# A change to a kernel

A Trainium2 kernel in Tile for eight cores. Each change is traced through the code before it is run; then its result is given, and at the end why.

## The inputs

From the reference program:

~~~python
kernel_name = 'mk_adj_resnorm_d2_adj_128_e95858'
def setup_float32(seed: int = 0):
    np.random.seed(seed)
    _w = jnp.asarray
    def _rec_inputs():
        import jax
        import jax.numpy as jnp
        _gk = jax.random.key(0)
        x = -0.000929 + 1 * jax.random.normal(jax.random.fold_in(_gk, 1), (3327, 128), jnp.float32)
        _w = (1.0 + jnp.arange(3327, dtype=jnp.float32)) ** -0.5
        _w = _w / _w.mean()
        _pij = jnp.clip(0.00480914 * _w[:, None] * _w[None, :], 0.0, 1.0)
        _a = jax.random.uniform(jax.random.fold_in(_gk, 2), (3327, 3327)) < _pij
        _a = jnp.logical_or(_a, jnp.eye(3327, dtype=bool))
        _af = _a.astype(jnp.float32)
        adj = _af
        return x, adj
    x, adj = _rec_inputs()
    def _L0_gnn_setup():
        import jax, jax.numpy as jnp
        import numpy as np
        N = 8192
        D = 128
        EDGE_P = 0.005
        key = jax.random.key(0)
        kx, ka, kb = jax.random.split(key, 3)
        x = jax.random.normal(kx, (N, D), dtype=jnp.float32)
        adj = (jax.random.uniform(ka, (N, N)) < EDGE_P).astype(jnp.float32)
        adj = jnp.maximum(adj, jnp.eye(N, dtype=jnp.float32))
        beta = jax.random.uniform(kb, (1,), dtype=jnp.float32)
        return {'x': x, 'adj': adj, 'beta': beta}
    _L0_gnn_all = _L0_gnn_setup()
    _L0_gnn_in = {k: v for k, v in _L0_gnn_all.items() if k in ('beta', )}
    del _L0_gnn_all
    def _L1_gnn_setup():
        import jax, jax.numpy as jnp
        import numpy as np
        N = 1024
        D = 128
        H = 8
        key = jax.random.key(0)
        ks = jax.random.split(key, 7)
        s = (D * H) ** (-0.5)
        return {'x': jax.random.normal(ks[0], (N, D), dtype=jnp.float32), 'spatial_encoding': jax.random.normal(ks[1], (N, N), dtype=jnp.float32), 'edge_encoding': jax.random.normal(ks[2], (N, N), dtype=jnp.float32), 'Wq': jax.random.normal(ks[3], (D * H, D), dtype=jnp.float32) * s, 'Wk': jax.random.normal(ks[4], (D * H, D), dtype=jnp.float32) * s, 'Wv': jax.random.normal(ks[5], (D * H, D), dtype=jnp.float32) * s, 'Wo': jax.random.normal(ks[6], (D, D * H), dtype=jnp.float32) * s}
    _L1_gnn_all = _L1_gnn_setup()
    _L1_gnn_in = {k: v for k, v in _L1_gnn_all.items() if k in ('Wq', 'Wk', 'Wv', 'Wo', )}
    del _L1_gnn_all
    return {
        "x": x,
        "adj": adj,
        "L0_gnn_beta": _L0_gnn_in["beta"],
        "L1_gnn_Wq": _L1_gnn_in["Wq"],
        "L1_gnn_Wk": _L1_gnn_in["Wk"],
        "L1_gnn_Wv": _L1_gnn_in["Wv"],
        "L1_gnn_Wo": _L1_gnn_in["Wo"],
    }
def setup_inputs():
    return {k: jnp.asarray(v).astype(jnp.bfloat16) for k, v in setup_float32(0).items()}
~~~

## The kernel

This version passes the check below.

~~~python
import concourse.bass as bass
import concourse.tile as tile
from concourse import mybir
from concourse.masks import make_identity
from concourse.kernels.custom_comms.mesh import tile_mesh_allgather_device
N = 3327
NP = 3328
D = 128
H = 8
NT = 26
NBK = 7
BW = 480
WC = [60] * 6 + [56]
XW = NT * 60
HG = 4
GL = 417 * 128
PAD = 144
OTL = PAD + 53376
CH = 416
GROUPS = [list(range(8))]
BF = mybir.dt.bfloat16
F32 = mybir.dt.float32
ACTF = mybir.ActivationFunctionType
ALU = mybir.AluOpType
AX = mybir.AxisListType
PSUM = bass.MemoryType.PSUM
LR = 105
SAFE = 40.0
RT = [(0, 104), (104, 104), (208, 104), (312, 105)]
def input_shard_spec():
    return {}
def kernel(tc, ins, outs):
    nc = tc.nc
    x, adj, beta = ins["x"], ins["adj"], ins["L0_gnn_beta"]
    wq, wk, wv, wo = ins["L1_gnn_Wq"], ins["L1_gnn_Wk"], ins["L1_gnn_Wv"], ins["L1_gnn_Wo"]
    out = outs[0]
    scale = float(D) ** -0.5
    pid = nc.partition_id()
    r416 = pid * 416
    r56 = pid * 56
    row_first = (r416 + 3326) % 3327
    row_last = (r416 + 415) % 3327
    off = 128 - pid * 16
    qkv_d = [nc.dram_tensor(n, [H, GL], BF) for n in ("q_scr", "k_scr", "v_scr")]
    ot_d = nc.dram_tensor("o_scr", [H + 1, OTL], F32)
    shift_d = [nc.dram_tensor(f"shift{g}", [4, NP], BF) for g in range(HG)]
    e_in = [nc.dram_tensor(f"e_own{b}", [128, NT * w], BF) for b, w in enumerate(WC)]
    e_d = [nc.dram_tensor(f"e_all{b}", [8, 128, NT * w], BF) for b, w in enumerate(WC)]
    pools = []
    psum_pools = []
    def mkpool(name, bufs, **kw):
        p = tc.alloc_tile_pool(name=name, bufs=bufs, **kw)
        pools.append(p)
        return p
    persist = mkpool("persist", 1)
    lw = mkpool("lw", 1)
    epool = mkpool("epool", 2)
    qk = mkpool("qk", 2)
    ps_s = tc.alloc_tile_pool(name="ps_s", bufs=2, space=PSUM)
    ps_v = tc.alloc_tile_pool(name="ps_v", bufs=1, space=PSUM)
    pro = tc.alloc_tile_pool(name="pro", bufs=1)
    ident = persist.tile([128, 128], BF, name="ident")
    x1 = persist.tile([128, 4, D], F32, name="x1")
    woT = persist.tile([128, H, D], BF, name="woT")
    fin = persist.tile([128, 4, D], BF, name="fin")
    mhalf = persist.tile([128, 1], F32, name="mhalf")
    eps_l0 = persist.tile([128, 1], F32, name="eps_l0")
    x_nat = persist.tile([128, NT, D], BF, name="x_nat")
    xT = persist.tile([128, NP], BF, name="xT")
    nb = persist.tile([128, NP], F32, name="nb")
    xl = persist.tile([128, 4, D], BF, name="xl")
    xlT = persist.tile([128, 4, 128], BF, name="xlT")
    nl = persist.tile([128, 4], F32, name="nl")
    nl_bg = persist.tile([128, 4], F32, name="nl_bg")
    beta_bc = persist.tile([128, 1], F32, name="beta_bc")
    wT = [persist.tile([128, H, 128], BF, name=f"wT{i}") for i in range(3)]
    bnext = persist.tile([128, D], F32, name="bnext")
    bsend = persist.tile([128, D], F32, name="bsend")
    def load_rows(dst, src, t, eng):
        if t == 0:
            eng.dma_start(out=dst[0:1], in_=src[bass.ds(row_first, 1), :])
            eng.dma_start(out=dst[1:105], in_=src[bass.ds(r416, 104), :])
        elif t < 3:
            eng.dma_start(out=dst[0:105], in_=src[bass.ds(r416 + (104 * t - 1), 105), :])
        else:
            eng.dma_start(out=dst[0:104], in_=src[bass.ds(r416 + 311, 104), :])
            eng.dma_start(out=dst[104:105], in_=src[bass.ds(row_last, 1), :])
    deferred = [False]
    def later(f):
        if deferred[0]:
            return f
        f()
    def ln_a(h, nr):
        st = lw.tile([128, 6], F32, name="ln_st")
        mv = lw.tile([128, 2], F32, name="ln_mv", bufs=2)
        rs = lw.tile([128, 1], F32, name="ln_rs", bufs=2)
        nc.vector.bn_stats(out=st[:nr], in_=h)
        nc.vector.bn_aggr(out=mv[:nr], in_=st[:nr])
        nc.gpsimd.tensor_scalar(out=rs[:nr], in0=mv[:nr, 1:2], scalar1=1e-5, scalar2=None, op0=ALU.add)
        nc.gpsimd.tensor_tensor(out=rs[:nr], in0=rs[:nr], in1=mhalf[:nr], op=ALU.pow)
        return mv, rs
    def ln_b(h, nr, o, ln):
        nc.vector.tensor_scalar(out=o, in0=h, scalar1=ln[0][:nr, 0:1], scalar2=ln[1][:nr], op0=ALU.subtract, op1=ALU.mult)
    def big(name):
        return lw.tile([128, NP], BF, name=name, tag="big", bufs=3)
    def e_rows(b, dst, eng):
        if b < 6:
            eng.dma_start(out=dst[0:60], in_=adj[bass.ds(pid * 60 + BW * b, 60), :])
        else:
            eng.dma_start(out=dst[0:55], in_=adj[bass.ds(r56 + 2880, 55), :])
            eng.dma_start(out=dst[55:56], in_=adj[bass.ds((r56 + 2935) % 3327, 1), :])
    def e_load(b0):
        a = qk.tile([128, NP], BF, name="qT" if b0 == 0 else "kT") if b0 < 4 else big("adj_e") if b0 == 6 else pro.tile([128, NP], BF, name="xsq", tag="xsq")
        nc.gpsimd.memset(a[:, N:NP], 0.0)
        e_rows(b0, a[0:60, 0:N], nc.sync)
        if b0 < 6:
            e_rows(b0 + 1, a[60:120, 0:N], nc.sync)
        return a
    def stile(shape, dt):
        return ps_s.tile(shape, dt, name="s", tag="s")
    def l0_mask_a(adjt, nr, c0, w):
        md = lw.tile([128, CH], F32, name="madd", bufs=2)
        nc.gpsimd.tensor_scalar(out=md[:nr, 0:w], in0=adjt[:nr, c0:c0 + w], scalar1=1e9, scalar2=-1e9,
                                op0=ALU.mult, op1=ALU.add)
        return md
    def l0_mask_b(cs, md, nr, c0, w):
        nc.vector.scalar_tensor_tensor(out=cs[:nr, c0:c0 + w], in0=cs[:nr, c0:c0 + w], scalar=beta_bc[:nr],
                                       in1=md[:nr, 0:w], op0=ALU.mult, op1=ALU.add)
    def l0_softmax(st, nm=8, parts=1, mid=lambda: None):
        nr = st["nr"]
        mx = lw.tile([128, 1], F32, name="mx")
        nc.vector.tensor_reduce(out=mx[:nr], in_=st["mxs"][:nr, 0:nm], op=ALU.max, axis=AX.X, negate=True)
        pr = big("pr")
        nc.gpsimd.memset(pr[:, N:NP], 0.0)
        sm = lw.tile([128, 2], F32, name="sm")
        cuts = [0, N] if parts == 1 else [0, 13 * 128, N]
        for k in range(parts):
            c0, c1 = cuts[k], cuts[k + 1]
            nc.scalar.activation(out=pr[:nr, c0:c1], in_=st["cs"][:nr, c0:c1], func=ACTF.Exp, bias=mx[:nr], scale=1.0,
                                 accum_out=sm[:nr, k:k + 1])
        mid()
        if parts == 2:
            nc.vector.tensor_add(out=sm[:nr, 0:1], in0=sm[:nr, 0:1], in1=sm[:nr, 1:2])
        st["pr"], st["sm"] = pr, sm
        if parts == 2:
            st["prT"] = pro.tile([128, NT, 106], BF, name="prT")
        else:
            st["prT"] = lw.tile([128, NP], F32, name="cs")[:].bitcast(BF)[:, 0:NT * 106].rearrange("p (t n) -> p t n", n=106)
    def l0_tr(st, t0, n, mk):
        nr, n = st["nr"], min(n, NT - t0)
        p = mk([128, n, 128], BF)
        for k in range(n):
            nc.tensor.transpose(p[:, k, :nr], st["pr"][:nr, (t0 + k) * 128:(t0 + k + 1) * 128], ident[:nr, :nr])
        return later(lambda: nc.vector.tensor_copy(out=st["prT"][:, t0:t0 + n, :nr], in_=p[:, 0:n, :nr]))
    def l0_pv(st, t, mk, k0, k1):
        nr = st["nr"]
        if k0 == 0:
            st["po"] = mk([128, 128], F32)
        for k in range(k0, k1):
            nc.tensor.matmul(st["po"][:nr], st["prT"][:, k, :nr], x_nat[:, k, :], start=(k == 0), stop=(k == NT - 1))
    def l0_x(st, t):
        nr = st["nr"]
        rv = lw.tile([128, 1], F32, name="rv")
        nc.vector.reciprocal(out=rv[:nr], in_=st["sm"][:nr, 0:1])
        hh = lw.tile([128, D], F32, name="hh")
        nc.vector.scalar_tensor_tensor(out=hh[:nr], in0=st["po"][:nr], scalar=rv[:nr], in1=xl[:nr, t, :],
                                       op0=ALU.mult, op1=ALU.add)
        st["hh"] = hh
        st["ln"] = ln_a(hh[:nr], nr)
    def l0_y(st, t):
        nr = st["nr"]
        x1b = lw.tile([128, D], BF, name="x1b")
        ln_b(st["hh"][:nr], nr, x1b[:nr], st["ln"])
        ln_b(st["hh"][:nr], nr, x1[:nr, t, :], st["ln"])
        st["x1b"] = x1b
    def l0_x1t(st, mk):
        nr = st["nr"]
        p = mk([128, 128], BF)
        nc.tensor.transpose(p[:, :nr], st["x1b"][:nr], ident[:nr, :nr])
        st["x1T"] = lw.tile([128, 128], BF, name="x1T")
        return later(lambda: nc.vector.tensor_copy(out=st["x1T"][:, :nr], in_=p[:, :nr]))
    def l0_qkv(st, t, i, k, mk, use_act):
        nr, i0 = st["nr"], RT[t][0]
        q0 = 0 if t == 0 else 1
        p = mk([128, 512], F32)
        nc.tensor.matmul(p[:nr], st["x1T"][:, :nr], wT[i][:].rearrange("c h m -> c (h m)")[:, k * 512:(k + 1) * 512],
                         start=True, stop=True)
        def out():
            qs = lw.tile([128, 4, 128], BF, name="qs", bufs=5)
            o = qs[:nr].rearrange("p h m -> p (h m)")
            if use_act:
                nc.scalar.copy(out=o, in_=p[:nr])
            else:
                nc.vector.tensor_copy(out=o, in_=p[:nr])
            nc.sync.dma_start(out=qkv_d[i][4 * k:4 * k + 4, (i0 + q0) * 128:(i0 + nr) * 128].rearrange("h (i m) -> i h m", m=128),
                              in_=qs[q0:nr])
        return later(out)
    def e_make(b0, eng=nc.scalar):
        a = adj_e[b0]
        nbk = 2 if b0 < 6 else 1
        w = WC[b0]
        ech = pro.tile([128, 2 * XW], BF, name="ech", bufs=2)
        ev = ech[:, 0:nbk * NT * w].rearrange("p (b t c) -> p b t c", b=nbk, c=w)
        for t0 in range(0, NT, 8):
            n = min(8, NT - t0)
            tag = "av" if t0 % 16 == 0 else "misc"
            p = ps_v.tile([128, 8, 128], BF, name=tag, tag=tag)
            for k in range(n):
                nc.tensor.transpose(p[:, k, :nbk * w], a[:nbk * w, (t0 + k) * 128:(t0 + k + 1) * 128], ident[:nbk * w, :nbk * w])
            nc.scalar.activation(out=ev[:, :, t0:t0 + n, :].rearrange("p b t c -> p t b c"),
                                 in_=p[:, 0:n, 0:nbk * w].rearrange("p t (b c) -> p t b c", c=w), func=ACTF.Exp, scale=2.0)
        if eng is not None:
            e_put(b0, ech, eng)
        return ech
    def e_put(b0, ech, eng):
        w = WC[b0]
        for b in range(max(b0, 1), min(b0 + 2, NBK)):
            eng.dma_start(out=e_in[b][:, :], in_=ech[:, (b - b0) * NT * w:(b - b0 + 1) * NT * w])
    def e_gather(b):
        tile_mesh_allgather_device(tc, e_d[b][:, :, :], e_in[b][:, :], replica_groups=GROUPS)
    def e_fetch(b):
        e = epool.tile([128, 8 * XW], BF, name="E")
        w = WC[b]
        ev = e[:, 0:8 * NT * w]
        nc.sync.dma_start(out=ev.rearrange("p (r f) -> p r f", r=8), in_=e_d[b][:, :, :].rearrange("r p f -> p r f"))
        return ev.rearrange("p (r t c) -> p t r c", r=8, c=w)
    banks = {}
    def misc(shape, dt):
        if "main" not in banks:
            return ps_v.tile(shape, dt, name="misc", tag="misc")
        return banks["main"].tile(shape, dt, name="misc", tag="misc", offset=6 * 2048)
    def alloc_qk():
        qT = qk.tile([128, NP], BF, name="qT")
        kT = qk.tile([128, NP], BF, name="kT")
        vA = qk.tile([128, NT, 80], BF, name="vA")
        nc.gpsimd.memset(qT[:], 0.0)
        nc.gpsimd.memset(kT[:], 1.0)
        nc.gpsimd.memset(vA[:, :, 64:80], 0.0)
        return {"qT": qT, "kT": kT, "vA": vA}
    def memset_v(h):
        h["vT"] = big("vT")
        nc.gpsimd.memset(h["vT"][:, 0:N], 1.0)
        nc.gpsimd.memset(h["vT"][:, N:NP], 0.0)
    def load_qk(h, hg, engs):
        for i, tl in enumerate((h["qT"], h["kT"], h["vT"])):
            for j in range(4):
                d = hg * 4 + j
                eng = engs[3] if i == 2 and j == 3 else engs[i]
                eng.dma_start(out=tl[32 * j:32 * j + 8, 0:N], in_=qkv_d[i][:, bass.ds(off + d * N, N)])
    def build_v(h, t0, n, mk):
        n = min(n, NT - t0)
        p = mk([128, n, 128], BF)
        for k in range(n):
            nc.tensor.transpose(p[:, k, :], h["vT"][:, (t0 + k) * 128:(t0 + k + 1) * 128], ident[:])
        return later(lambda: nc.vector.tensor_copy(out=h["vA"][:, t0:t0 + n, 0:64].rearrange("p a (j c) -> p a j c", c=16),
                                                   in_=p[:, 0:n, :].rearrange("p a (j c) -> p a j c", c=32)[:, :, :, 0:16]))
    def l0_tasks(t):
        st = {"nr": LR}
        nr = st["nr"]
        def begin():
            st["cs"] = lw.tile([128, NP], F32, name="cs")
            st["mxs"] = lw.tile([128, 8], F32, name="mxs")
            st["adj"] = big("adj_bg")
            load_rows(st["adj"][:, 0:N], adj, t, nc.gpsimd if t == 1 else nc.sync)
        def chunk(c):
            c0, w = c * CH, min(CH, N - c * CH)
            def start():
                cs = st["cs"]
                nc.vector.tensor_scalar(out=cs[:nr, c0:c0 + w], in0=nb[:nr, c0:c0 + w], scalar1=nl_bg[:nr, t:t + 1],
                                        scalar2=1e-7, op0=ALU.mult, op1=ALU.add)
            def rcp(q0):
                cs, qw = st["cs"], min(104, w - q0)
                if q0 == 0:
                    st["md"] = l0_mask_a(st["adj"], nr, c0, w)
                nc.vector.reciprocal(out=cs[:nr, c0 + q0:c0 + q0 + qw], in_=cs[:nr, c0 + q0:c0 + q0 + qw])
            def mult():
                cs = st["cs"]
                p = misc([128, CH], F32)
                nc.tensor.matmul(p[:nr, 0:w], xlT[:, t, :nr], xT[:, c0:c0 + w], start=True, stop=True)
                return lambda: nc.vector.tensor_mul(out=cs[:nr, c0:c0 + w], in0=p[:nr, 0:w], in1=cs[:nr, c0:c0 + w])
            def mask():
                l0_mask_b(st["cs"], st["md"], nr, c0, w)
            def cmax():
                nc.vector.tensor_reduce(out=st["mxs"][:nr, c:c + 1], in_=st["cs"][:nr, c0:c0 + w], op=ALU.max, axis=AX.X)
            return ([(0.35, start)] + [(0.72, lambda q0=q0: rcp(q0)) for q0 in range(0, w, 104)] +
                    [(0.5, mult), (0.56, mask), (0.5, cmax)])
        tasks = [(0.1, begin)]
        for c in range(8):
            tasks += chunk(c)
        tasks += [(1.0, lambda: l0_softmax(st))]
        tasks += [(1.0, lambda t0=t0: l0_tr(st, t0, 4, misc)) for t0 in range(0, NT, 4)]
        tasks += [(0.5, lambda k0=k0: l0_pv(st, t, misc, k0, min(k0 + 4, NT))) for k0 in range(0, NT, 4)]
        tasks += [(0.9, lambda: l0_x(st, t)), (0.8, lambda: l0_y(st, t)), (1.0, lambda: l0_x1t(st, misc))]
        tasks += [(1.0, lambda i=i, k=k: l0_qkv(st, t, i, k, misc, False)) for k in range(2) for i in range(3)]
        return tasks
    def score_bound():
        mw = pro.tile([128, 2], F32, name="mw")
        for i in range(2):
            w2 = pro.tile([128, 8, D], BF, name="w2")
            rs = pro.tile([128, 8], F32, name="rs")
            nc.vector.tensor_mul(out=w2[:], in0=wn[i][:], in1=wn[i][:])
            nc.vector.tensor_reduce(out=rs[:], in_=w2[:], op=ALU.add, axis=AX.X)
            nc.vector.tensor_reduce(out=mw[:, i:i + 1], in_=rs[:], op=ALU.max, axis=AX.X)
        mwb = pro.tile([128, 2], BF, name="mwb")
        nc.vector.tensor_copy(out=mwb[:], in_=mw[:])
        p = misc([1, 2, 128], BF)
        for i in range(2):
            nc.tensor.transpose(p[:, i, :], mwb[:, i:i + 1], ident[:])
        mx2 = pro.tile([1, 2], F32, name="mx2")
        nc.vector.tensor_reduce(out=mx2[:], in_=p[:], op=ALU.max, axis=AX.X)
        fl = persist.tile([1, 1], mybir.dt.int32, name="flag")
        nc.vector.tensor_mul(out=mx2[:, 0:1], in0=mx2[:, 0:1], in1=mx2[:, 1:2])
        nc.vector.tensor_scalar(out=fl[:], in0=mx2[:, 0:1], scalar1=(SAFE / (H * D ** 0.5)) ** 2, scalar2=None, op0=ALU.is_gt)
        return fl
    def row_shift(h, hg):
        d0 = hg * 4
        def rows(n0):
            qn = lw.tile([128, 128], BF, name="f_q")
            for j in range(4):
                nc.sync.dma_start(out=qn[32 * j:32 * j + 8], in_=qkv_d[0][:, bass.ds(off + ((d0 + j) * N + n0), 128)])
            mxs = lw.tile([128, 4, 8], F32, name="f_mx")
            for c in range(8):
                w = min(CH, N - c * CH)
                a = lw.tile([128, CH], BF, name="f_adj")
                nc.sync.dma_start(out=a[:, 0:w], in_=adj[bass.ds(n0, 128), c * CH:c * CH + w])
                a2 = lw.tile([128, CH], F32, name="madd", bufs=2)
                nc.vector.tensor_scalar(out=a2[:, 0:w], in0=a[:, 0:w], scalar1=2.0, scalar2=None, op0=ALU.mult)
                for j in range(4):
                    p = misc([128, 512], F32)
                    nc.tensor.matmul(p[:, 0:w], qn[32 * j:32 * j + 8, :], h["kT"][32 * j:32 * j + 8, c * CH:c * CH + w],
                                     start=True, stop=True)
                    sc = lw.tile([128, CH], F32, name="madd", bufs=2)
                    nc.vector.scalar_tensor_tensor(out=sc[:, 0:w], in0=p[:, 0:w], scalar=scale, in1=a2[:, 0:w],
                                                   op0=ALU.mult, op1=ALU.add)
                    nc.vector.tensor_reduce(out=mxs[:, j, c:c + 1], in_=sc[:, 0:w], op=ALU.max, axis=AX.X)
            mx = lw.tile([128, 4], F32, name="f_m")
            nc.vector.tensor_reduce(out=mx[:], in_=mxs[:], op=ALU.max, axis=AX.X)
            mb = lw.tile([128, 4], BF, name="f_mb")
            nc.vector.tensor_scalar(out=mb[:], in0=mx[:], scalar1=-1.0 / scale, scalar2=None, op0=ALU.mult)
            p = misc([4, 128], BF)
            nc.tensor.transpose(p[:], mb[:], ident[:])
            mt = lw.tile([4, 128], BF, name="f_t")
            nc.vector.tensor_copy(out=mt[:], in_=p[:])
            nc.sync.dma_start(out=shift_d[hg][:, bass.ds(n0, 128)], in_=mt[:])
        with tc.If(flag != 0):
            with tc.For_i(0, 25 * 128, 128) as n0:
                rows(n0)
            rows(N - 128)
            for j in range(4):
                nc.sync.dma_start(out=h["qT"][32 * j + 8:32 * j + 9, 0:N], in_=shift_d[hg][j:j + 1, 0:N])
    prologue = tc.manual_schedule()
    prologue.__enter__()
    nc.scalar.preload_act_table_set("sqrt_and_others")
    nc.vector.memset(x_nat[:, NT - 1, :], 0.0)
    nc.vector.memset(xl[:], 0.0)
    ones_bf = pro.tile([128, 128], BF, name="ones_bf")
    nc.vector.memset(ones_bf[:], 1.0)
    nc.sync.dma_start(out=x_nat[:, 0:13, :], in_=x[0:1664, :].rearrange("(t p) c -> p t c", p=128))
    nc.scalar.dma_start(out=x_nat[:, 13:25, :], in_=x[1664:3200, :].rearrange("(t p) c -> p t c", p=128))
    nc.sync.dma_start(out=x_nat[0:127, 25, :], in_=x[3200:3327, :])
    load_rows(xl[:, 0, :], x, 0, nc.scalar)
    beta_sb = pro.tile([1, 1], BF, name="beta_sb")
    nc.scalar.dma_start(out=beta_sb[:], in_=beta[:].unsqueeze(0))
    make_identity(nc, ident[:])
    adj_e = {0: e_load(0)}
    adj_l0 = big("adj_l0")
    load_rows(adj_l0[:, 0:N], adj, 0, nc.scalar)
    nc.gpsimd.memset(mhalf[:], -0.5)
    nc.gpsimd.memset(eps_l0[:], 1e-7)
    half = persist.tile([128, 1], F32, name="half")
    nc.gpsimd.memset(half[:], 0.5)
    for t in range(1, 4):
        load_rows(xl[:, t, :], x, t, nc.gpsimd)
    adj_e[2] = e_load(2)
    wn = []
    for i, wsrc in enumerate((wq, wk, wv)):
        wt = pro.tile([128, 8, D], BF, name=f"w_nat{i}")
        nc.sync.dma_start(out=wt[:], in_=wsrc[:, :].rearrange("(b p) c -> p b c", p=128))
        wn.append(wt)
    wo_nat = pro.tile([128, 1024], BF, name="wo_nat")
    nc.sync.dma_start(out=wo_nat[:], in_=wo[:, :])
    md0 = epool.tile([128, 8 * XW], BF, name="E")[:, 0:2 * NP].bitcast(F32)
    for c0 in range(0, N, 3 * CH):
        w3 = min(3 * CH, N - c0)
        nc.gpsimd.tensor_scalar(out=md0[:LR, c0:c0 + w3], in0=adj_l0[:LR, c0:c0 + w3], scalar1=1e9, scalar2=-1e9,
                                op0=ALU.mult, op1=ALU.add)
    xsq = pro.tile([128, NP], BF, name="xsq", tag="xsq")
    for t0 in (0, 13):
        p = stile([128, 13, 128], BF)
        for k in range(13):
            nc.tensor.transpose(p[:, k, :], x_nat[:, t0 + k, :], ident[:])
        src = p[:].rearrange("p a b -> p (a b)")
        nc.vector.tensor_copy(out=xT[:, t0 * 128:(t0 + 13) * 128], in_=src)
        nc.scalar.activation(out=xsq[:, t0 * 128:(t0 + 13) * 128], in_=src, func=ACTF.Square)
    nl2 = persist.tile([128, 4], F32, name="nl2")
    sqj = pro.tile([128, 128], F32, name="sqj")
    def local_norms(t0, t1):
        for t in range(t0, t1):
            nc.scalar.activation(out=sqj[:], in_=xl[:, t, :], func=ACTF.Square, accum_out=nl2[:, t:t + 1])
    def local_pow(t0, t1):
        nc.gpsimd.tensor_tensor(out=nl[:, t0:t1], in0=nl2[:, t0:t1], in1=half[:].to_broadcast([128, t1 - t0]), op=ALU.pow)
    def local_t(t0, t1):
        p = misc([128, t1 - t0, 128], BF)
        for t in range(t0, t1):
            nc.tensor.transpose(p[:, t - t0, :], xl[:, t, :], ident[:])
        nc.vector.tensor_copy(out=xlT[:, t0:t1, :], in_=p[:])
    local_norms(0, 1)
    local_pow(0, 1)
    hd = alloc_qk()
    nc.gpsimd.memset(fin[:], 0.0)
    nc.gpsimd.memset(bnext[:], 0.0)
    nc.gpsimd.memset(bsend[:], 0.0)
    zpad = pro.tile([H + 1, PAD], F32, name="zpad")
    nc.gpsimd.memset(zpad[:], 1.0)
    nc.gpsimd.memset(zpad[0:H], 0.0)
    nc.gpsimd.dma_start(out=ot_d[:, 0:PAD], in_=zpad[:])
    nc.gpsimd.dma_start(out=ot_d[:, PAD + 16 * N:OTL], in_=zpad[:])
    local_t(0, 1)
    for c0 in range(0, NP, 1536):
        w = min(1536, NP - c0)
        p = stile([128, 3, 512], F32)
        for k in range(0, w, 512):
            ww = min(512, w - k)
            nc.tensor.matmul(p[:, k // 512, 0:ww], ones_bf[:], xsq[:, c0 + k:c0 + k + ww], start=True, stop=True)
        nc.scalar.activation(out=nb[:, c0:c0 + w], in_=p[:].rearrange("p a b -> p (a b)")[:, 0:w], func=ACTF.Sqrt)
    nc.scalar.preload_act_table_set("natural_log_exp_and_others")
    adj_e[4] = e_load(4)
    pb = misc([128, 1], F32)
    nc.tensor.matmul(pb[:], ones_bf[0:1, :], beta_sb[:], start=True, stop=True)
    nc.vector.tensor_copy(out=beta_bc[:], in_=pb[:])
    nr = LR
    cs0 = lw.tile([128, NP], F32, name="cs")
    st0 = {"nr": LR, "cs": cs0, "mxs": lw.tile([128, 8], F32, name="mxs")}
    for c0 in range(0, N, 3 * CH):
        w3 = min(3 * CH, N - c0)
        nc.scalar.activation(out=cs0[:nr, c0:c0 + w3], in_=nb[:nr, c0:c0 + w3], func=ACTF.Ln, scale=nl[:nr, 0:1], bias=eps_l0[:nr])
        nc.scalar.activation(out=cs0[:nr, c0:c0 + w3], in_=cs0[:nr, c0:c0 + w3], func=ACTF.Exp, scale=-1.0)
    def scores0(ci):
        c0 = ci * 3 * CH
        w3 = min(3 * CH, N - c0)
        p = stile([128, 3, 512], F32)
        for k in range(0, w3, CH):
            ww = min(CH, w3 - k)
            nc.tensor.matmul(p[:nr, k // CH, 0:ww], xlT[:, 0, :nr], xT[:, c0 + k:c0 + k + ww], start=True, stop=True)
        for k in range(0, w3, CH):
            ww = min(CH, w3 - k)
            nc.vector.scalar_tensor_tensor(out=cs0[:nr, c0 + k:c0 + k + ww], in0=p[:nr, k // CH, 0:ww], scalar=beta_bc[:nr],
                                           in1=cs0[:nr, c0 + k:c0 + k + ww], op0=ALU.mult, op1=ALU.mult)
        eng = nc.gpsimd if ci == 1 else nc.vector
        eng.tensor_tensor(out=cs0[:nr, c0:c0 + w3], in0=cs0[:nr, c0:c0 + w3], in1=md0[:nr, c0:c0 + w3], op=ALU.add)
    def max0(ci):
        c0 = ci * 3 * CH
        w3 = min(3 * CH, N - c0)
        nc.vector.tensor_reduce(out=st0["mxs"][:nr, ci:ci + 1], in_=cs0[:nr, c0:c0 + w3], op=ALU.max, axis=AX.X)
    scores0(0)
    scores0(1)
    max0(0)
    own0 = e_make(0)
    e0 = epool.tile([128, 8 * XW], BF, name="E")
    tile_mesh_allgather_device(tc, e0[:].rearrange("p (r f) -> p r f", r=8), own0[:, 0:XW], "R p f -> S p R f",
                               replica_groups=GROUPS)
    e_cur = e0[:].rearrange("p (r t c) -> p t r c", r=8, c=60)
    scores0(2)
    max0(2)
    max0(1)
    local_norms(1, 4)
    e_make(2)
    def weight_t(i, tag, copy):
        p = ps_v.tile([128, 8, 128], BF, name=tag, tag=tag)
        for b in range(8):
            nc.tensor.transpose(p[:, b, :], wn[i][:, b, :], ident[:])
        copy(out=wT[i][:].rearrange("c h m -> c m h"), in_=p[:].rearrange("c b (q h) -> c (b q) h", h=H))
    def mid0():
        weight_t(0, "misc", nc.vector.tensor_copy)
        weight_t(1, "av", nc.vector.tensor_copy)
    l0_softmax(st0, 3, 2, mid0)
    adj_e[6] = e_load(6)
    for t0 in (0, 13):
        l0_tr(st0, t0, 13, stile)
    weight_t(2, "misc", nc.scalar.copy)
    l0_pv(st0, 0, stile, 0, NT)
    own4 = e_make(4, None)
    memset_v(hd)
    l0_x(st0, 0)
    l0_y(st0, 0)
    l0_x1t(st0, stile)
    mks = [stile, stile, misc, lambda sh, dt: ps_v.tile(sh, dt, name="av", tag="av")]
    for i in range(3):
        for k in range(2):
            l0_qkv(st0, 0, i, k, mks[(2 * i + k) % 4], k == 0)
    own6 = e_make(6, None)
    load_qk(hd, 0, (nc.sync, nc.scalar, nc.gpsimd, nc.gpsimd))
    e_put(4, own4, nc.sync)
    e_put(6, own6, nc.sync)
    bg_first = l0_tasks(1)
    bg_first.pop(0)[1]()
    flag = nc.values_load(score_bound()[0:1, 0:1], min_val=0, max_val=1)
    row_shift(hd, 0)
    local_t(1, 4)
    local_pow(1, 4)
    p = misc([128, 8, 128], BF)
    for h in range(H):
        nc.tensor.transpose(p[:, h, :], wo_nat[:].rearrange("o (m h) -> o h m", h=H)[:, h, :], ident[:])
    nc.vector.tensor_copy(out=woT[:], in_=p[:])
    nc.vector.tensor_copy(out=nl_bg[:], in_=nl[:])
    e_gather(1)
    nc.gpsimd.dma_start(out=e_d[0][:, :, :].rearrange("r p f -> p r f"), in_=e0[:].rearrange("p (r f) -> p r f", r=8))
    heads = {0: hd}
    prologue.__exit__(None, None, None)
    pro.release()
    ps_v.release()
    ps_s.release()
    ps_m = mkpool("ps_m", 1, space=PSUM, reuse_waits="tile")
    banks["main"] = ps_m
    work = mkpool("work", 5, reuse_waits="tile")
    small = mkpool("small", 1, reuse_waits="tile")
    def finish_tasks(t):
        i0, nr = RT[t]
        st = {}
        def load():
            st["orow"] = big("orow")[:].bitcast(F32)[:, 0:(H + 1) * 128].rearrange("p (h m) -> p h m", m=128)
            nc.sync.dma_start(out=st["orow"][:nr],
                              in_=ot_d[:, bass.ds(PAD - off + i0 * 128, nr * 128)].rearrange("h (i m) -> i h m", m=128))
        def recip():
            st["rec"] = small.tile([128, 128], F32, name="rec")
            nc.vector.reciprocal(out=st["rec"][:nr], in_=st["orow"][:nr, H, :])
        def norm(h0):
            if h0 == 0:
                st["on"] = small.tile([128, H, 128], BF, name="on")
            nc.vector.tensor_mul(out=st["on"][:nr, h0:h0 + 4], in0=st["orow"][:nr, h0:h0 + 4, :],
                                 in1=st["rec"][:nr].unsqueeze(1).to_broadcast([nr, 4, 128]))
        def trans(h0):
            if h0 == 0:
                st["tr"] = misc([128, 8, 128], BF)
                st["oT"] = small.tile([128, H, 128], BF, name="oT")
            p = st["tr"]
            for h in range(h0, h0 + 4):
                nc.tensor.transpose(p[:, h, :nr], st["on"][:nr, h, :], ident[:nr, :nr])
            if h0:
                return later(lambda: nc.vector.tensor_copy(out=st["oT"][:, :, :nr], in_=p[:, :, :nr]))
        def proj(h0):
            if h0 == 0:
                st["py"] = misc([128, D], F32)
            py = st["py"]
            for h in range(h0, h0 + 4):
                nc.tensor.matmul(py[:nr], st["oT"][:, h, :nr], woT[:, h, :], start=(h == 0), stop=(h == H - 1))
            def add():
                hh = st["hh"] = small.tile([128, D], F32, name="hh2")
                if t == 0:
                    nc.vector.tensor_copy(out=bsend[0:1, :], in_=py[0:1])
                nc.vector.tensor_add(out=hh[:nr], in0=py[:nr], in1=x1[:nr, t, :])
                st["ln"] = ln_a(hh[:nr], nr)
            if h0:
                return later(add)
        def done():
            ln_b(st["hh"][:nr], nr, fin[:nr, t, :], st["ln"])
        def swap():
            bevery = big("bevery")[:].bitcast(F32)[:, 0:8 * D].rearrange("p (r c) -> p r c", r=8)
            tile_mesh_allgather_device(tc, bevery, bsend[:], "R p f -> S p R f", replica_groups=GROUPS)
            nc.gpsimd.dma_start(out=bnext[104:105, :], in_=bevery[0:1, bass.ds((pid + 1) % 8, 1), :])
        if t == 3:
            nc.vector.tensor_add(out=x1[:nr, 3, :], in0=x1[:nr, 3, :], in1=bnext[:nr])
        tasks = [(1.0, load), (0.87, recip), (0.6, lambda: norm(0)), (0.6, lambda: norm(4)), (0.5, lambda: trans(0)), (1.0, lambda: trans(4)), (0.5, lambda: proj(0)), (1.0, lambda: proj(4)), (0.4, done)]
        return tasks + [(0.3, swap)] if t == 0 else tasks
    def store_rows(ts):
        nt = len(ts)
        every = big("every")[:, 0:8 * nt * D]
        tile_mesh_allgather_device(tc, every.rearrange("p (r f) -> p r f", r=8),
                                   fin[:, ts[0]:ts[0] + nt, :].rearrange("p a b -> p (a b)"),
                                   "R p f -> S p R f", replica_groups=GROUPS)
        ev = every.rearrange("p (r t c) -> p r t c", r=8, c=D)
        o7 = out[0:2912, :].rearrange("(r i) o -> i r o", i=416)
        for k, t in enumerate(ts):
            i0, nr = RT[t]
            p0 = 1 if t == 0 else 0
            g0 = i0 + p0 - 1
            eng = nc.sync
            eng.dma_start(out=o7[g0:g0 + nr - p0], in_=ev[p0:nr, 0:7, k, :])
            nr7 = nr if t < 3 else 104
            (eng if nt > 1 else nc.scalar).dma_start(out=out[2912 + g0:2912 + g0 + nr7 - p0, :], in_=ev[p0:nr7, 7, k, :])
    paired = []
    for t0 in range(0, 24, 3):
        for j in range(4):
            paired.append([(t0 + q, (j + q) % 4) for q in range(3)])
    paired += [[(24, 0), (24, 1), (24, 2)], [(25, 0), (25, 1), (25, 2)], [(24, 3), (25, 3)]]
    order = [(t, j) for t in range(NT) for j in range(4)]
    alone = [[], []]
    for k in range(2):
        c = 0
        while c < len(order):
            n = (4, 3)[(len(alone[k]) + k) % 2]
            alone[k].append(order[c:c + n])
            c += n
    NPAIR = len(order)
    NG = len(paired)
    def marks(groups):
        seq = [p for g in groups for p in g]
        heads_at = [[i for i, p in enumerate(seq) if p[1] == j] for j in range(4)]
        return [(i == heads_at[p[1]][0], i == heads_at[p[1]][-1]) for i, p in enumerate(seq)]
    marks_of = {id(g): marks(g) for g in (paired, alone[0], alone[1])}
    units = [(hg, b) for hg in range(HG) for b in range(NBK)]
    pend = []
    def emit_av(item, av):
        hg, b, pr, pairs, base, mk = item
        vA = heads[hg]["vA"]
        for k, (t, j) in enumerate(pairs):
            nc.tensor.matmul(av[32 * j:32 * j + 32, 0:8 * WC[b]], vA[:, t, 16 * j:16 * j + 32], pr[:, k, :],
                             start=mk[base + k][0], stop=mk[base + k][1])
        if base + len(pairs) == NPAIR:
            osb = small.tile([128, BW], F32, name="osb", bufs=2)
            nw = min(BW, N - b * BW)
            nc.vector.tensor_copy(out=osb[:, 0:nw], in_=av[:, 0:nw])
            for j in range(4):
                c0 = PAD + (hg * 4 + j) * N + b * BW
                eng = nc.sync if j % 2 else nc.scalar if (hg, b) == (HG - 1, NBK - 1) else nc.gpsimd
                eng.dma_start(out=ot_d[:, c0:c0 + nw], in_=osb[32 * j:32 * j + 9, 0:nw])
    deferred[0] = True
    with tc.manual_schedule(engines={mybir.EngineType.PE, mybir.EngineType.DVE}):
        held = []
        purse, rest = [0.0, 0.0], [0]
        def side(tasks, steps):
            purse[:] = [0.0, sum(c for c, _ in tasks) / steps]
            return tasks
        def run(tasks):
            purse[0] += purse[1]
            rest[0] -= 1
            if held:
                held.pop()()
                rest[0] = 1 if last else 2
            elif rest[0] > 0:
                pass
            elif tasks and purse[0] >= tasks[0][0]:
                c, task = tasks.pop(0)
                purse[0] -= c
                r = task()
                if r:
                    held.append(r)
        bg = []
        av, turn = None, 0
        for ui, (hg, b) in enumerate(units):
            w = 8 * WC[b]
            if b == 0:
                fl = finish_tasks(hg - 1) if hg > 0 else []
                if hg == 3:
                    bg = side([(1.5, lambda: None)] + fl + [(1.0, lambda: store_rows([0, 1, 2]))], 30)
                else:
                    bg = side([(1.5, lambda: None)] + fl + (l0_tasks(hg + 1) if hg else bg_first), 6 * NG - 4)
            e_next = None
            if hg == 0 and b + 2 < NBK:
                e_gather(b + 2)
            h = heads[hg]
            last = hg + 1 < HG and b == NBK - 1
            base = gi = phase = 0
            groups = paired if bg or held or last else alone[turn]
            for pairs in groups:
                if gi == 2 and ui + 1 < len(units):
                    e_next = e_fetch(units[ui + 1][1])
                n = len(pairs)
                nbank, off_b = (3, 3) if groups is paired else (4 - turn, 4)
                s = ps_m.tile([128, nbank, 512], F32, name=f"score{turn}_{off_b}", offset=off_b * 2048 * turn)
                turn = 1 - turn
                for k, (t, j) in enumerate(pairs):
                    nc.tensor.matmul(s[:, k, 0:w], h["kT"][32 * j:32 * j + 9, t * 128:(t + 1) * 128],
                                     h["qT"][32 * j:32 * j + 9, b * BW:b * BW + w], start=True, stop=True)
                if gi == 1:
                    while pend and pend[0][:2] != (hg, b):
                        emit_av(pend.pop(0), av)
                    if ui == 0:
                        deferred[0] = False
                        for t0 in range(0, NT, 8):
                            build_v(hd, t0, 8, misc if t0 % 16 else
                                    lambda sh, dt: ps_m.tile(sh, dt, name="av", tag="av", offset=7 * 2048))
                        deferred[0] = True
                elif gi % 2 == 1:
                    if gi == 3:
                        av = ps_m.tile([128, 512], F32, name="av", tag="av", offset=7 * 2048)
                    while len(pend) > 1:
                        emit_av(pend.pop(0), av)
                pe = work.tile([128, 4, BW], BF, name="pe", bufs=3)
                nc.scalar.activation(out=pe[:, 0:n, 0:w], in_=s[:, 0:n, 0:w], func=ACTF.Exp, scale=scale)
                pm = work.tile([128, 4, BW], BF, name="pm")
                k0 = 0
                while k0 < n:
                    t = pairs[k0][0]
                    same = [k for k in range(k0, n) if pairs[k][0] == t]
                    if len(same) > 1 or k0 == n - 1:
                        k1 = k0 + len(same)
                        ev = e_cur[:, t].unsqueeze(1).to_broadcast([128, k1 - k0, 8, w // 8])
                    else:
                        k1 = k0 + 1
                        while k1 < n and pairs[k1][0] == pairs[k1 - 1][0] + 1:
                            k1 += 1
                        k1 = n if k1 == n and n > 2 and groups is paired or k1 == n and pairs[-1][0] - t == n - 1 - k0 else k0 + 1
                        ev = e_cur[:, t:t + k1 - k0]
                    def cut(tl):
                        return tl[:, k0:k1, 0:w].rearrange("p t (r c) -> p t r c", r=8)
                    nc.vector.tensor_mul(out=cut(pm), in0=cut(pe), in1=ev)
                    k0 = k1
                pend.append((hg, b, pm[:, :, 0:w], pairs, base, marks_of[id(groups)]))
                base += n
                gi += 1
                run(bg)
                if last and phase == 0 and not bg and not held:
                    heads[hg + 1] = alloc_qk()
                    memset_v(heads[hg + 1])
                    load_qk(heads[hg + 1], hg + 1, (nc.sync, nc.gpsimd, nc.sync, nc.gpsimd))
                    phase = gi
                elif last and phase and gi == phase + 7:
                    row_shift(heads[hg + 1], hg + 1)
                    bg = side([(0.5, lambda t0=t0: build_v(heads[units[ui + 1][0]], t0, 4, misc)) for t0 in range(0, NT, 4)],
                              NG - gi - 4)
            if last:
                assert phase and gi > phase + 14 and not bg and not held, (gi, phase, len(bg))
            e_cur = e_next
        while pend:
            emit_av(pend.pop(0), av)
        deferred[0] = False
        for _, f in finish_tasks(3):
            f()
    store_rows([3])
    for pool in reversed(pools):
        pool.release()
~~~

## The check

Each version is built for the chip and then run in the instruction-level simulator with its race detector on. The run must end, and the outputs must be finite and agree with the reference within bounds. A version can fail by a data race, a semaphore race, a deadlock, NaN or inf, wrong values, a read of memory that it has not written, or a refusal by the build. The simulator fills memory that was never written with NaN and refuses most reads of bytes that still belong to an earlier tile. Tile gives a tile its slot at its first write; tiles of one tag take their slots in the order in which the code first writes them, while other ready work may be reordered; a deadlock over slots is found when the kernel is built. The race detector takes semaphore waits and drains, with what follows from them, as order. Queue order serves between TensorE's matmuls and transposes, except in the row-tile case below; on another engine it does not order a compute instruction's write after an earlier compute instruction's read, whatever the distance. It also counts as data races, when nothing orders them, two engines on one PSUM bank and 32-partition quadrant, reads included; two matmuls from different row tiles of one tiling mode into one bank and quadrant; and two Pool instructions in which different Q7 cores both read or both write the same 16 partitions, the cores being counted from each operand's start partition. A wait on an engine's compute instruction covers its earlier compute instructions. Most reads of SBUF or PSUM bytes last written under another tensor's name are refused, padding included.

## Change 1, to the kernel above

~~~diff
--- before.py
+++ after.py
@@ -247,6 +247,8 @@
                 d = hg * 4 + j
                 eng = engs[3] if i == 2 and j == 3 else engs[i]
                 eng.dma_start(out=tl[32 * j:32 * j + 8, 0:N], in_=qkv_d[i][:, bass.ds(off + d * N, N)])
+    def load_qk0(i, tl, j, eng):
+        eng.dma_start(out=tl[32 * j:32 * j + 8, 0:N], in_=qkv_d[i][:, bass.ds(off + j * N, N)])
     def build_v(h, t0, n, mk):
         n = min(n, NT - t0)
         p = mk([128, n, 128], BF)
@@ -293,16 +295,14 @@
         tasks += [(0.9, lambda: l0_x(st, t)), (0.8, lambda: l0_y(st, t)), (1.0, lambda: l0_x1t(st, misc))]
         tasks += [(1.0, lambda i=i, k=k: l0_qkv(st, t, i, k, misc, False)) for k in range(2) for i in range(3)]
         return tasks
+    def bound_squares():
+        for i in range(2):
+            nc.gpsimd.tensor_mul(out=w2[i][:], in0=wn[i][:], in1=wn[i][:])
+    def bound_rows():
+        for i in range(2):
+            nc.vector.tensor_reduce(out=rsum[:, 8 * i:8 * i + 8], in_=w2[i][:], op=ALU.add, axis=AX.X)
     def score_bound():
-        mw = pro.tile([128, 2], F32, name="mw")
-        for i in range(2):
-            w2 = pro.tile([128, 8, D], BF, name="w2")
-            rs = pro.tile([128, 8], F32, name="rs")
-            nc.vector.tensor_mul(out=w2[:], in0=wn[i][:], in1=wn[i][:])
-            nc.vector.tensor_reduce(out=rs[:], in_=w2[:], op=ALU.add, axis=AX.X)
-            nc.vector.tensor_reduce(out=mw[:, i:i + 1], in_=rs[:], op=ALU.max, axis=AX.X)
-        mwb = pro.tile([128, 2], BF, name="mwb")
-        nc.vector.tensor_copy(out=mwb[:], in_=mw[:])
+        nc.vector.tensor_reduce(out=mwb[:], in_=rsum[:].rearrange("p (i b) -> p i b", i=2), op=ALU.max, axis=AX.X)
         p = misc([1, 2, 128], BF)
         for i in range(2):
             nc.tensor.transpose(p[:, i, :], mwb[:, i:i + 1], ident[:])
@@ -407,14 +407,9 @@
     local_norms(0, 1)
     local_pow(0, 1)
     hd = alloc_qk()
-    nc.gpsimd.memset(fin[:], 0.0)
-    nc.gpsimd.memset(bnext[:], 0.0)
-    nc.gpsimd.memset(bsend[:], 0.0)
-    zpad = pro.tile([H + 1, PAD], F32, name="zpad")
-    nc.gpsimd.memset(zpad[:], 1.0)
-    nc.gpsimd.memset(zpad[0:H], 0.0)
-    nc.gpsimd.dma_start(out=ot_d[:, 0:PAD], in_=zpad[:])
-    nc.gpsimd.dma_start(out=ot_d[:, PAD + 16 * N:OTL], in_=zpad[:])
+    w2 = [pro.tile([128, 8, D], BF, name=f"w2{i}") for i in range(2)]
+    rsum = pro.tile([128, 16], F32, name="rsum")
+    mwb = pro.tile([128, 2], BF, name="mwb")
     local_t(0, 1)
     for c0 in range(0, NP, 1536):
         w = min(1536, NP - c0)
@@ -446,56 +441,54 @@
             ww = min(CH, w3 - k)
             nc.vector.scalar_tensor_tensor(out=cs0[:nr, c0 + k:c0 + k + ww], in0=p[:nr, k // CH, 0:ww], scalar=beta_bc[:nr],
                                            in1=cs0[:nr, c0 + k:c0 + k + ww], op0=ALU.mult, op1=ALU.mult)
-        eng = nc.gpsimd if ci == 1 else nc.vector
+        eng = nc.gpsimd if ci < 2 else nc.vector
         eng.tensor_tensor(out=cs0[:nr, c0:c0 + w3], in0=cs0[:nr, c0:c0 + w3], in1=md0[:nr, c0:c0 + w3], op=ALU.add)
     def max0(ci):
         c0 = ci * 3 * CH
         w3 = min(3 * CH, N - c0)
         nc.vector.tensor_reduce(out=st0["mxs"][:nr, ci:ci + 1], in_=cs0[:nr, c0:c0 + w3], op=ALU.max, axis=AX.X)
-    scores0(0)
-    scores0(1)
-    max0(0)
-    own0 = e_make(0)
-    e0 = epool.tile([128, 8 * XW], BF, name="E")
-    tile_mesh_allgather_device(tc, e0[:].rearrange("p (r f) -> p r f", r=8), own0[:, 0:XW], "R p f -> S p R f",
-                               replica_groups=GROUPS)
-    e_cur = e0[:].rearrange("p (r t c) -> p t r c", r=8, c=60)
-    scores0(2)
-    max0(2)
-    max0(1)
-    local_norms(1, 4)
-    e_make(2)
     def weight_t(i, tag, copy):
         p = ps_v.tile([128, 8, 128], BF, name=tag, tag=tag)
         for b in range(8):
             nc.tensor.transpose(p[:, b, :], wn[i][:, b, :], ident[:])
         copy(out=wT[i][:].rearrange("c h m -> c m h"), in_=p[:].rearrange("c b (q h) -> c (b q) h", h=H))
+    scores0(0)
+    scores0(1)
+    own0 = e_make(0, None)
+    scores0(2)
+    e_put(0, own0, nc.sync)
+    max0(0)
+    max0(2)
+    max0(1)
+    bound_squares()
+    e0 = epool.tile([128, 8 * XW], BF, name="E")
+    tile_mesh_allgather_device(tc, e0[:].rearrange("p (r f) -> p r f", r=8), own0[:, 0:XW], "R p f -> S p R f",
+                               replica_groups=GROUPS)
+    e_cur = e0[:].rearrange("p (r t c) -> p t r c", r=8, c=60)
+    local_norms(1, 4)
+    weight_t(0, "misc", nc.scalar.copy)
     def mid0():
-        weight_t(0, "misc", nc.vector.tensor_copy)
         weight_t(1, "av", nc.vector.tensor_copy)
+    def av_bank(shape, dt):
+        return ps_v.tile(shape, dt, name="av", tag="av")
     l0_softmax(st0, 3, 2, mid0)
     adj_e[6] = e_load(6)
-    for t0 in (0, 13):
-        l0_tr(st0, t0, 13, stile)
+    l0_tr(st0, 0, 13, stile)
+    l0_pv(st0, 0, av_bank, 0, 13)
+    l0_tr(st0, 13, 13, stile)
+    l0_pv(st0, 0, av_bank, 13, NT)
     weight_t(2, "misc", nc.scalar.copy)
-    l0_pv(st0, 0, stile, 0, NT)
-    own4 = e_make(4, None)
-    memset_v(hd)
+    bound_rows()
     l0_x(st0, 0)
+    own2 = e_make(2, None)
     l0_y(st0, 0)
     l0_x1t(st0, stile)
-    mks = [stile, stile, misc, lambda sh, dt: ps_v.tile(sh, dt, name="av", tag="av")]
+    memset_v(hd)
+    mks = [stile, stile, misc, av_bank]
     for i in range(3):
         for k in range(2):
             l0_qkv(st0, 0, i, k, mks[(2 * i + k) % 4], k == 0)
-    own6 = e_make(6, None)
-    load_qk(hd, 0, (nc.sync, nc.scalar, nc.gpsimd, nc.gpsimd))
-    e_put(4, own4, nc.sync)
-    e_put(6, own6, nc.sync)
-    bg_first = l0_tasks(1)
-    bg_first.pop(0)[1]()
-    flag = nc.values_load(score_bound()[0:1, 0:1], min_val=0, max_val=1)
-    row_shift(hd, 0)
+    fl0 = score_bound()
     local_t(1, 4)
     local_pow(1, 4)
     p = misc([128, 8, 128], BF)
@@ -503,8 +496,30 @@
         nc.tensor.transpose(p[:, h, :], wo_nat[:].rearrange("o (m h) -> o h m", h=H)[:, h, :], ident[:])
     nc.vector.tensor_copy(out=woT[:], in_=p[:])
     nc.vector.tensor_copy(out=nl_bg[:], in_=nl[:])
+    own4 = e_make(4, None)
+    own6 = e_make(6, None)
+    for j in range(4):
+        load_qk0(0, hd["qT"], j, nc.sync if j < 3 else nc.gpsimd)
+        load_qk0(1, hd["kT"], j, nc.scalar if j < 3 else nc.gpsimd)
+    for j in range(4):
+        load_qk0(2, hd["vT"], j, nc.gpsimd)
+    e_put(2, own2, nc.sync)
+    e_put(4, own4, nc.sync)
+    e_put(6, own6, nc.sync)
+    bg_first = l0_tasks(1)
+    bg_first.pop(0)[1]()
+    nc.gpsimd.memset(fin[:], 0.0)
+    nc.gpsimd.memset(bnext[:], 0.0)
+    nc.gpsimd.memset(bsend[:], 0.0)
+    zpad = pro.tile([H + 1, PAD], F32, name="zpad")
+    nc.gpsimd.memset(zpad[:], 1.0)
+    nc.gpsimd.memset(zpad[0:H], 0.0)
+    nc.gpsimd.dma_start(out=ot_d[:, 0:PAD], in_=zpad[:])
+    nc.gpsimd.dma_start(out=ot_d[:, PAD + 16 * N:OTL], in_=zpad[:])
     e_gather(1)
     nc.gpsimd.dma_start(out=e_d[0][:, :, :].rearrange("r p f -> p r f"), in_=e0[:].rearrange("p (r f) -> p r f", r=8))
+    flag = nc.values_load(fl0[0:1, 0:1], min_val=0, max_val=1)
+    row_shift(hd, 0)
     heads = {0: hd}
     prologue.__exit__(None, None, None)
     pro.release()
@@ -644,7 +659,8 @@
                 if hg == 3:
                     bg = side([(1.5, lambda: None)] + fl + [(1.0, lambda: store_rows([0, 1, 2]))], 30)
                 else:
-                    bg = side([(1.5, lambda: None)] + fl + (l0_tasks(hg + 1) if hg else bg_first), 6 * NG - 4)
+                    first = fl + l0_tasks(hg + 1) if hg else [(0.5, lambda t0=t0: build_v(hd, t0, 4, misc)) for t0 in range(0, NT, 4)] + bg_first
+                    bg = side([(0.6 if hg == 0 else 1.5, lambda: None)] + first, 6 * NG - 4)
             e_next = None
             if hg == 0 and b + 2 < NBK:
                 e_gather(b + 2)
@@ -665,12 +681,6 @@
                 if gi == 1:
                     while pend and pend[0][:2] != (hg, b):
                         emit_av(pend.pop(0), av)
-                    if ui == 0:
-                        deferred[0] = False
-                        for t0 in range(0, NT, 8):
-                            build_v(hd, t0, 8, misc if t0 % 16 else
-                                    lambda sh, dt: ps_m.tile(sh, dt, name="av", tag="av", offset=7 * 2048))
-                        deferred[0] = True
                 elif gi % 2 == 1:
                     if gi == 3:
                         av = ps_m.tile([128, 512], F32, name="av", tag="av", offset=7 * 2048)
~~~

### Trace

1. The diff, hunk by hunk.
 - `load_qk0`: new helper, one 8-row DMA into `hd`'s qT, kT or vT.
 - `bound_squares`, `bound_rows`, `score_bound`: the squares move to Pool, with `w2` as two tiles, `rsum` [128,16] F32 and `mwb` [128,2] BF; one max reduce writes `mwb`.
 - The memsets of `fin`, `bnext`, `bsend` and the `zpad` DMAs move late.
 - `scores0`: chunk 0's add goes to Pool. `e_make`, `e_put`, `weight_t`, `l0_pv` and `memset_v` are reordered; `po` moves to tag `av`; `own2` is kept and put later.
 - `flag` and `row_shift(hd, 0)` move to the end of the prologue.
 - Main loop: the `ui == 0` block that ran all of `build_v(hd, ...)` at `gi == 1` is removed. Seven `build_v(hd, t0, 4, misc)` tasks go ahead of `bg_first`, behind a 0.6 empty task.

2. The bound. `bound_squares` writes `w2[0]` and `w2[1]` from SBUF `wn`, legal on Pool. `bound_rows` fills `rsum` columns 0:8 and 8:16. The view `"p (i b) -> p i b"` with i=2 is [128,2,8], reduced over X to [128,2]. This is a max into BF, not an accumulation, and the value was cast to BF before too. Every byte read has a writer: closed.

3. Space in `pro`, bytes per partition: xsq 6656, w_nat 6144, wo_nat 2048, ech 12480, prT 5512, ones_bf 256, sqj 512, zpad 576, w2 now 4096, small tiles about 200; together about 38480. The pools that follow in that space hold pe 11520 + pm 19200 = 30720, plus small 512+2048+2048+512+3840 = 8960, together 39680. The pools underneath are the same in both phases, and the later phase is larger, so the growth of 2 KiB sets no new maximum.

4. `ech` has 2 bufs, and four tiles are live in turn: own0, own2, own4, own6. own4 takes own0's slot, whose readers (`e_put(0, ...)` and the gather) come earlier. own6 takes own2's slot, whose reader `e_put(2, own2, nc.sync)` is written after `own6 = e_make(6, None)`. Is that a cycle? The ACT write of own6 waits for the SP DMA of own2. Ahead of that DMA on SP stand the qT loads, which need `qkv_d[0]` and the memset of qT, both produced before own6. Nothing on SP before `e_put(2, ...)` needs own6 or the scalar-queue kT loads behind it. No cycle appears in the printed dependences.

5. `po` in tag `av` (one buf): the previous user is `weight_t(1, "av", ...)`, whose copy is written before. `l0_pv(st0, 0, av_bank, 0, 13)` starts the group and the second call continues it with start False. Between them only transposes into the `s` slots run. `l0_x` reads `po` before `e_make(2, None)` takes `av` again. The accumulation bank is not cleared by a transpose in another bank, as the Trainium skill's PSUM page confines clearing to the written bank. Closed.

6. DRAM: `e_put(0, own0, nc.sync)` covers b in range(1,2), so e_in[1] is ready for `e_gather(1)`. `e_put(2, ...)` fills e_in[2] and e_in[3] before `e_gather(2)` at ui 0. `zpad` and `fin` are set before their first readers. Closed.

7. The removed `build_v` block. Who writes `vA[:, t, 0:64]` before `emit_av` reads `vA[:, t, 16 * j:16 * j + 32]`? `alloc_qk` writes only `vA[:, :, 64:80]`. `build_v` is the only writer of 0:64, and it now runs through `run(bg)` at the end of each group.

8. The budget. NG = 8*4+3 = 35, so steps = 6*35-4 = 206. A chunk costs 0.35 + 4*0.72 + 0.5 + 0.56 + 0.5 = 4.79, and the last, with w = 415, also has four `rcp`. Eight chunks give 38.32. Softmax 1, tr 7, pv 3.5, x/y/x1t 2.7, qkv 6 bring `bg_first` to 58.52 (`begin` was popped). Adding 0.6 and 7*0.5 gives 62.62, so `purse[1]` = 0.304.

9. The loop by hand at ui = 0; `groups` is `paired` because `bg` is not empty, and `rest` starts at 0.
 - gi 0: group 0 joins `pend`; purse 0.304 < 0.6, no task.
 - gi 1: `pend[0][:2]` equals (0, 0), no emission; purse 0.608, the empty task is popped, 0.008 left.
 - gi 2: purse 0.312 < 0.5, no task.
 - gi 3: `pend` holds groups 0, 1, 2. `av` is made, and `while len(pend) > 1` emits groups 0 and 1. Only afterwards does `run` find 0.616 >= 0.5 and issue the transposes of `build_v(0, 4)`; with `deferred[0]` True its copy goes into `held`.
 - gi 4: the held copy writes vA tiles 0 to 3.

10. Group 0 is (0,0), (1,1), (2,2). Its first matmul reads `vA[:, 0, 0:32]`, which is written only by the copy at gi 4, later in the code. Could reordering help? PE and DVE run as written under `manual_schedule(engines=...)`, and the dependence recorded is the copy waiting for the earlier read, not the reverse. Could some earlier tile have put values there? The `vA` tag in `qk` is used only by `alloc_qk`, and `hd` is its first tile, so bytes 0:64 of each row were never written.

11. The next groups. Build 4..7 is due at gi 6 (rest 2, 1, 0), its copy at gi 7 in `run`, after that trip's emissions. Group 4, tiles 3, 4 and 5, is emitted at gi 7, so tiles 4 and 5 are read unwritten too. Tile 8 (build gi 9, copy gi 10) is first read at gi 11, so from there the stream is ahead. The fault covers the first tiles of unit 0 on every schedule.

12. PSUM for the new tasks: `misc` at bank 6, 4*128 BF = 1 KiB; scores use banks 0 to 5 in `paired`, `av` bank 7. No conflict there.

13. Weighing. The prologue changes close. The one certain fault is the first `emit_av` at gi 3, reading 0:64 of `vA` before any `build_v`. The failing event is a read of memory never written; the same bytes hold the NaN fill, so a report of NaN in `av` is the near alternative. The forecast is a refused or flagged read of unwritten SBUF.

Verdict before the run: it reads memory that it has not written, or goes out of bounds (chance of passing: 3 in 100).

### Result

The version read memory that it had not written, or went out of bounds.

~~~text
concourse.bass_interp.WorkerFailure: Worker process crashed during simulation: 2 (exit code 1), 3 (exit code 1), 4 (exit code 1), 6 (exit code 1), 7 (exit code 1), 8 (exit code 1)
Worker 2 raised RuntimeError: Attempt to read data for sbuf tensor vA_229 (id: 41) accessed memory that's uninitialized
(The other workers' errors are in this exception's `raised`, and on stderr.)
~~~

## Trying a fix

Steps 9 to 11 found this fault: worker 2's message names `vA_229`, uninitialized, which is the read before any `build_v` copy. The repair must write tiles 0 to 5 before the emissions of `gi` 3 to 7; one eight-tile build at `gi == 1` does it, and the rest stay background tasks.

~~~diff
--- before.py
+++ after.py
@@ -660,5 +660,5 @@
                     bg = side([(1.5, lambda: None)] + fl + [(1.0, lambda: store_rows([0, 1, 2]))], 30)
                 else:
-                    first = fl + l0_tasks(hg + 1) if hg else [(0.5, lambda t0=t0: build_v(hd, t0, 4, misc)) for t0 in range(0, NT, 4)] + bg_first
+                    first = fl + l0_tasks(hg + 1) if hg else [(0.5, lambda t0=t0: build_v(hd, t0, 4, misc)) for t0 in range(8, NT, 4)] + bg_first
                     bg = side([(0.6 if hg == 0 else 1.5, lambda: None)] + first, 6 * NG - 4)
             e_next = None
@@ -682,4 +682,8 @@
                     while pend and pend[0][:2] != (hg, b):
                         emit_av(pend.pop(0), av)
+                    if ui == 0:
+                        deferred[0] = False
+                        build_v(hd, 0, 8, misc)
+                        deferred[0] = True
                 elif gi % 2 == 1:
                     if gi == 3:
~~~

Tiles 0 to 7 are copied at `gi` 1. With 61.62 over 206 steps, the purse gains 0.299; the remaining builds fall at `gi` 3, 6, 9, 12 and 15, each copied one trip later. Tile 8 is first read at 11 and tile 12 at 19, so all are ready. The eight-tile build fills only bank 6. The main risk is a race or wrong value in the reordered prologue, hidden until now. Chance of passing: 85 in 100.

The patched version passed the check.

The pass confirms that five builds can stay in the queue once tiles 0 to 7 have a fixed place; on a chip the patched version was not run. The patch cures the fault and silences nothing. It gives up the spreading of two of seven builds, which again stand before the first `emit_av`. The code shows another place, the prologue after the vT loads; that was not tried. No run tested a prologue hunk alone.

## Why change 1 failed

The deciding rule, that a matmul's read of unwritten memory is refused, comes from the check; the order comes from the code. Before the change, the `ui == 0` block at `gi == 1`, with `deferred[0] = False`, placed every copy ahead of the first `emit_av`.

A chip would be harmed too: by code order the matmuls precede the copy and would sum leftover SBUF contents into the output (not run).

The trace in hindsight. Steps 7 to 11 decided it, and they hold. Step 11 mattered for the patch: tiles 4 and 5 were late as well. By the same count, building only the first four tiles early would also be in time: six builds would stay queued, the first of them, for tiles 4 to 7, would be issued at gi 3 and copied at gi 4, and tile 4 is first read at gi 7. That smaller patch was not run, and it would rest on the pace of the queue; eight tiles cover every read up to gi 9 without it. The refusal settles step 13's doubt between a refused read and NaN. The patched version keeps the reordered prologue, and its pass raised no fault in the `ech`, `po` and `w2` doubts of steps 2 to 6.

To carry over. When a change moves the only writer of a tile from a fixed place into a paced task queue, count the first trips by hand, with the deferred copy's extra trip, and compare each copy's trip with the first read.
